# A change to a kernel

A Trainium2 kernel in raw Bass. Each change is traced through the code before it is run; then its result is given, and at the end why.

## The inputs

From the reference program:

~~~python
kernel_name = 'mk_gnn_resnorm_d2_gnn_r8_aa1f7c'
~~~

The reference program's inputs, by name, type and shape:

~~~text
x: float32 [6250, 128]
src: int32 [106250]
dst: int32 [106250]
edge_attr_20: float32 [106250, 20]
edge_weight: float32 [106250]
L0_gnn_W_in: float32 [128, 128]
L0_gnn_b_in: float32 [128]
L0_gnn_Wf1: float32 [20, 128]
L0_gnn_bf1: float32 [128]
L0_gnn_Wf2: float32 [128, 128]
L0_gnn_bf2: float32 [128]
L0_gnn_Wo1: float32 [128, 128]
L0_gnn_bo1: float32 [128]
L0_gnn_Wo2: float32 [128, 128]
L0_gnn_bo2: float32 [128]
L1_gnn_Wl1: float32 [128, 128]
L1_gnn_bl1: float32 [128]
L1_gnn_Wr1: float32 [128, 128]
L1_gnn_Wl2: float32 [128, 128]
L1_gnn_bl2: float32 [128]
L1_gnn_Wr2: float32 [128, 128]
~~~

## The kernel

This version passes the check below. Parts that the changes do not touch are left out, as marked.

~~~python
from contextlib import ExitStack
import numpy as np
import concourse.bass as bass
from concourse import mybir
F32 = mybir.dt.float32
BF16 = mybir.dt.bfloat16
I32 = mybir.dt.int32
ALU = mybir.AluOpType
ACT = mybir.ActivationFunctionType
AX = mybir.AxisListType
P = 128
LOG2 = float(np.log(2.0))
CAP = 20.0
EPS = 1e-5
def gnn_program(nc, x, src, dst, edge_attr, edge_weight, W_in, b_in, Wf1, bf1, Wf2, bf2, Wo1, bo1,
                Wo2, bo2, Wl1, bl1, Wr1, Wl2, bl2, Wr2, out):
    N, F = x.shape
    E, K = edge_attr.shape
    assert F == P
    T = -(-E // P)
    U = 8
    Q = -(-T // (4 * U)) * U
    NI = Q // U
    TP = 4 * Q
    NW = -(-N // P)
    GW = 7
    NG = NW // GW
    NP = NW * P
    AW = NP + P
    SL = -(-T // P)
    TC = SL * P
    FULLT = E // P
    REST = E - FULLT * P
    FULLQ = E // (4 * P)
    RESTQ = E - FULLQ * 4 * P
    C = 4
    assert NW == NG * GW and N % P and SL == GW and TC >= TP and REST and FULLQ == Q - 1 and C == 4
    def internal(name, shape, dt=F32):
        return nc.dram_tensor(name, shape, dt, kind="Internal").ap()
# ... lines 40 to 43 left out
    acc_dram = [[internal(f"acc_dram{l}_{j}", [AW, F]) for j in range(2 * C)] for l in range(3)]
    with ExitStack() as ctx:
        def sb(name, shape, dt=F32):
            return ctx.enter_context(nc.sbuf_tensor(name, shape, dt))
        def sem(name):
            return ctx.enter_context(nc.semaphore(name))
        x_sb = sb("x_sb", [P, NW, F])
        root = sb("root", [P, NP])
# ... lines 52 to 62 left out
        ident = sb("ident", [P, P])
# ... lines 64 to 68 left out
        wT = sb("wT", [P, 4, F])
# ... lines 70 to 79 left out
        eps_col = sb("eps_col", [P, 1])
        tail_col = sb("tail_col", [P, 3])
        NB = 5
# ... lines 83 to 104 left out
        lo_hot = sb("lo_hot", [P, 2, 4, P], BF16)
        hi_hot = sb("hi_hot", [P, 2, 4, NW], BF16)
        yv = sb("yv", [P, 2, GW, F])
        stats = sb("stats", [P, GW, 6])
        mv = sb("mv", [P, GW, 2])
        rs = sb("rs", [P, 4, GW])
        rcnt = sb("rcnt", [P, 2, NW])
        flat = ring[:, :, :, :].rearrange("p u j f -> p (u j f)")
        yT = rows[:, :, :, :].rearrange("p u j f -> p (u j f)")[:, 0:GW * F].rearrange("p (w f) -> p w f", f=F)
        gT = sums[:, :, :, :].rearrange("p b j f -> p (b j f)")[:, 0:GW * F]
        nS = act_buf[:, :, :].rearrange("p b c -> p (b c)")[:, 0:2 * GW * F].rearrange("p (b c) -> p b c", b=2)
        copies = [v[:, 0:C * GW * F].rearrange("p (k w f) -> p k w f", k=C, f=F) for v in (flat, aggT)]
        nT = aggT[:, 4 * GW * F:5 * GW * F]
        def te(v):
            return v.rearrange("p (s e) -> p s e", e=P)
# ... lines 120 to 129 left out
        ps = ctx.enter_context(nc.psum_tensor("ps", [P, 8, 512], F32))
        def wide(k):
            return ps[:, 2 * k:2 * k + 2, :].rearrange("p b c -> p (b c)")
        def windows(v):
            return v.rearrange("p (w f) -> p w f", f=F)
# ... lines 135 to 144 left out
        arrived = [sem(f"arrived{u}") for u in range(U)]
        windows_loaded = [sem(f"windows_loaded{u}") for u in range(U)]
        added = [[sem(f"added{b}_{j}") for j in range(C)] for b in range(2)]
        of_layers = {"stored0 stored1 y_done copies_loaded0 copies_loaded1 copies_summed agg_sb": (0, 1, 2),
                     "nt_psum nt_soft ssp out_psum sum_done": (0,),
                     "var_done rstd": (0, 2),
                     "rows_psum row_done": (1, 2),
                     "yt_psum yt_sb root_psum root_done": (0, 1)}
        node = [{n: sem(f"{n}_{l}") for ns, ls in of_layers.items() if l in ls for n in ns.split()} for l in range(3)]
        block = ctx.enter_context(nc.Block())
        STAGED = 2 * NI + 1
        def edge_steps(eng, skew, step):
            for u in range(U):
                step(0, u)
            with eng.Fori(1, NI) as i:
                for u in range(U):
                    step(i, u)
            for u in range(skew):
                step(NI, u)
        def back(i, u, k):
            d = u - k
            i, u = i + d // U, d % U
            if isinstance(i, int) and not 0 <= i < NI:
                return None
            return i, u, i * U + u
        def later(q, n):
            return not isinstance(q, int) or q >= n
        def wait_added(eng, k, v, q, base, ago, accumulators=range(C)):
            if base or later(q, 2 + 2 * ago):
                for j in accumulators:
                    eng.wait_ge(added[v % 2][j], 16 * (base // 2 + k * (U // 2) + v // 2 - ago))
        def load_firsts(eng, regs, q):
            eng.load(regs, first_row[0:1, bass.ds(4 * q, 4)])
            return [eng.snap(r, min_val=0, max_val=NP - P) for r in regs]
        def two_ways(eng, ordered, general, chain=(0,)):
            eng.wait_ge(s["flag_ready"], 1)
            way = eng.alloc_register("way")
            eng.load([way], flag[0:1, 0:1])
            with eng.If_eq(way, 1):
                before = chain[0]
                ordered()
            with eng.Else():
                if chain[0] != before:
                    chain[0] = before
                general()
        def all_stored(eng, n, extra=0):
            eng.wait_ge(n["stored0"], 16 * (NG - NG // 2 + extra))
            eng.wait_ge(n["stored1"], 16 * (NG // 2))
        @block.sync
        def _(sp):
# ... lines 195 to 198 left out
            def load_x(g):
                w0, w1 = g * GW, min((g + 1) * GW, NW - 1)
                sp.dma_start(x_sb[:, w0:w1, :], x[w0 * P:w1 * P, :].rearrange("(w p) f -> p w f", p=P)).then_inc(x_loaded[g], 16)
                if w1 < (g + 1) * GW:
                    sp.dma_start(x_sb[0:N - w1 * P, w1, :], x[w1 * P:N, :]).then_inc(x_loaded[g], 16)
            def load_te(v, d):
                t3 = te(v)
                sp.dma_start(t3[:, 0:SL - 1, :], d[0:whole * P].rearrange("(s t e) -> t s e", t=P, e=P)).then_inc(s["te_loads"], 16)
                sp.dma_start(t3[0:part, SL - 1, :], d[whole * P:FULLT * P].rearrange("(t e) -> t e", e=P)).then_inc(s["te_loads"], 16)
                sp.dma_start(t3[part:part + 1, SL - 1, 0:REST], d[FULLT * P:E].rearrange("(t e) -> t e", t=1)).then_inc(s["te_loads"], 16)
# ... lines 209 to 286 left out
            def general_edges(l):
                def step(i, u):
                    q = i * U + u
                    if u % 2 == 0:
                        if l == 0:
                            load_features(q, u)
                        load_keys(q, u, dst if l else src, l * Q)
                sp_steps(step)
            def store(l, h):
                n = node[l]
                w0 = h * GW
                sp.wait_ge(n["y_done"], h + 1)
                if l < 2:
                    target = (x1_dram, h1_dram)[l]
                    sp.dma_start(target[w0 * P:(w0 + GW) * P, :].rearrange("(w p) f -> p w f", p=P),
                                 x_sb[:, w0:w0 + GW, :] if l == 0 else yv[:, h % 2]).then_inc(n[f"stored{h % 2}"], 16)
                else:
                    full = min(GW, NW - 1 - w0)
                    sp.dma_start(out[w0 * P:(w0 + full) * P, :].rearrange("(w p) f -> p w f", p=P),
                                 yv[:, h % 2, 0:full, :]).then_inc(n[f"stored{h % 2}"], 16)
                    if full < GW:
                        sp.dma_start(out[(NW - 1) * P:N, :], yv[0:N - (NW - 1) * P, h % 2, full, :]).then_inc(n[f"stored{h % 2}"], 16)
            def node_traffic(l, summed):
                n = node[l]
                if summed:
                    for a in added[0] + added[1]:
                        sp.wait_ge(a, 16 * Q // 2 * (l + 1))
                for g in range(NG + 1):
                    if summed and g < NG:
                        for b in range(2):
                            if g:
                                sp.wait_ge(n["copies_summed"], 2 * g - 1 + b)
                            for k in range(C):
                                sp.dma_start(copies[b][:, k], acc_dram[l][C * b + k][g * GW * P:(g + 1) * GW * P, :]
                                             .rearrange("(w p) f -> p w f", p=P)).then_inc(n[f"copies_loaded{b}"], 16)
                    if g >= 1:
                        store(l, g - 1)
            def ordered():
                sp.wait_ge(s["h_stored"], 16 * NG)
                sp.wait_ge(s["zero_stored"], 16 * (2 * C + 1))
                sp.wait_ge(s["rel_stored"], 16)
                sp.wait_ge(s["first_ready"], 1)
                sp_steps(ordered0)
                node_traffic(0, True)
                node_traffic(1, False)
                node_traffic(2, False)
            def general():
                sp.wait_ge(s["zeroed"], 2)
                for a in acc_dram[1] + acc_dram[2]:
                    sp.dma_start(a.rearrange("(p w) f -> p (w f)", p=P), aggT[:, :]).then_inc(s["zero_stored"], 16)
                general_edges(0)
                node_traffic(0, True)
                general_edges(1)
                node_traffic(1, True)
                general_edges(2)
                node_traffic(2, True)
# ... lines 343 to 345 left out
        def _(pool):
            def const(ins):
                ins.then_inc(s["chainp"], 1)
                const.n += 1
                pool.wait_ge(s["chainp"], const.n)
# ... lines 351 to 365 left out
            def gather(table, i, u, ring_free, staged0):
                q = i * U + u
                if u % 4 == 0:
                    pool.wait_ge(s["idx_staged"], staged0 + 2 * i + u // 4 + 1)
                if later(q, U):
                    pool.wait_ge(ring_free[0], ring_free[1] + q - U + 1)
                pool.sem_inc(s["quads_begun"], 1)
                for j in range(4):
                    nc.gpsimd.indirect_dma_start(
                        out=ring[:, u, j, :], out_offset=None, in_=table[:, :],
                        in_offset=bass.IndirectOffsetOnAxis(ap=idx_stage[:, u // 4, 4 * (u % 4) + j:4 * (u % 4) + j + 1], axis=0),
                    ).then_inc(arrived[u], 16)
            def add(l, k, v, q, base):
                pool.wait_ge(s["add_idx_ready"], base + q + 1)
                pool.wait_ge(s["sums_sb"], base + q + 1)
                for j in range(C):
                    wait_added(pool, k, v, q, base, 0, [j])
                    pool.sem_inc(s["adds_begun"], 1)
                    nc.gpsimd.indirect_dma_start(
                        out=acc_dram[l][C * (v % 2) + j][:, :],
                        out_offset=bass.IndirectOffsetOnAxis(ap=add_idx[:, v % 4, j:j + 1], axis=0),
                        in_=sums[:, v % 4, j, :], in_offset=None, compute_op=ALU.add,
                    ).then_inc(added[v % 2][j], 16)
            def ordered():
                pool.wait_ge(s["zero_stored"], 16 * (2 * C + 1))
                edge_steps(pool, 0, lambda i, u: add(0, i, u, i * U + u, 0))
                for l, table in ((1, x1_dram), (2, h1_dram)):
                    all_stored(pool, node[l - 1])
                    edge_steps(pool, 0, lambda i, u: gather(table, i, u, (s[f"agg_ready{l}"], 0), STAGED * (l - 1)))
            def general():
                pool.wait_ge(s["zero_stored"], 16 * (6 * C + 1))
                pool.wait_ge(s["h_stored"], 16 * NG)
                for l, table in enumerate((h_dram, x1_dram, h1_dram)):
                    if l:
                        all_stored(pool, node[l - 1])
                    def step(i, u):
                        if back(i, u, 0):
                            gather(table, i, u, (s["sums_ready"], l * Q), STAGED * l)
                        c = back(i, u, 3)
                        if c:
                            add(l, *c, l * Q)
                    edge_steps(pool, 3, step)
            two_ways(pool, ordered, general)
        @block.scalar
        def _(act):
            chain = [0]
            def link(ins):
                chain[0] += 1
                ins.then_inc(s["chaina"], 1)
                act.wait_ge(s["chaina"], chain[0])
            for g in range(NG + 1):
                if g < NG:
                    act.wait_ge(s["xt_psum"], g + 1)
                    if g >= 1:
                        act.wait_ge(s["h_psum"], g)
                    nc.scalar.copy(xT, wide(g % 2)[:, 0:GW * P]).then_inc(s["xt_sb"], 1)
                if g >= 1:
                    act.wait_ge(s["h_psum"], g)
# ... lines 424 to 433 left out
            def stage(table, i, half, round0, seen0):
                if seen0 or later(i, 1):
                    for u in range(4 * half, 4 * half + 4):
                        act.wait_ge(arrived[u], 64 * (round0 + i))
                nc.scalar.copy(idx_stage[:, half, :], table[:, bass.ds(i * 32 + 16 * half, 16)]).then_inc(s["idx_staged"], 1)
            def stage_steps(table, round0, seen0):
                def step(i, u):
                    if u == 4:
                        stage(table, i + 1, 0, round0, seen0)
                    if u == 0 and later(i, 1):
                        stage(table, i, 1, round0, seen0)
                return step
# ... lines 446 to 466 left out
            def keep_sums(k, v, q, base):
                act.wait_ge(s["sums_ready"], base + q + 1)
                wait_added(act, k, v, q, base, 1)
                nc.scalar.copy(sums[:, v % 4], ps[:, 5 + v % 2, :].rearrange("p (j f) -> p j f", f=F)).then_inc(s["sums_sb"], 1)
# ... lines 471 to 482 left out
            def general_step(l):
                stages = stage_steps(src_idx if l else dst_idx, NI * l, l > 0)
                def step(i, u):
                    c = back(i, u, 4)
                    if c:
                        keep_sums(*c, l * Q)
                    if l == 0:
                        radial(i, u)
                    if back(i, u, 0):
                        stages(i, u)
                return step
            def node_phase(l, summed):
                n = node[l]
                for g in range(NG + 2):
                    if summed and g < NG:
                        act.wait_ge(n["copies_summed"], 2 * (g + 1))
                        if g >= 1:
                            act.wait_ge(n["nt_psum" if l == 0 else "rows_psum"], g)
                        nc.scalar.copy(gT, wide(1)[:, 0:GW * F]).then_inc(n["agg_sb"], 1)
                    if l == 0 and g < NG:
                        act.wait_ge(n["nt_psum"], g + 1)
                        if g >= 1:
                            act.wait_ge(n["ssp"], g)
                        v = wide(2)[:, 0:GW * F]
                        link(nc.scalar.activation(nT, v, ACT.Relu, bias=cap_bo1[:, :], scale=-1.0))
                        link(nc.scalar.activation(nT, nT, ACT.Exp, bias=cap_col[:, :], scale=-1.0))
                        nc.scalar.activation(nT, nT, ACT.Ln, bias=half_col[:, :], scale=0.5).then_inc(n["nt_soft"], 1)
                    h = g - 1
                    if l != 1 and 0 <= h < NG:
                        act.wait_ge(n["var_done"], h + 1)
                        link(nc.scalar.activation(rs[:, 0, :], mv[:, :, 1], ACT.Ln, bias=eps_col[:, :]))
                        nc.scalar.activation(rs[:, 1, :], rs[:, 0, :], ACT.Exp, scale=-0.5).then_inc(n["rstd"], 1)
                    h = g - 2
                    if l < 2 and h >= 0:
                        act.wait_ge(n["yt_psum"], h + 1)
                        if h >= 1:
                            act.wait_ge(n["root_psum"], h)
                        nc.scalar.copy(yT.rearrange("p w f -> p (w f)"), wide(1)[:, 0:GW * F]).then_inc(n["yt_sb"], 1)
                        act.wait_ge(n["root_psum"], h + 1)
                        nc.scalar.copy(root[:, h * GW * F:(h + 1) * GW * F], wide(3)[:, 0:GW * F]).then_inc(n["root_done"], 1)
            def ordered():
                act.wait_ge(s["te_sb"], 4)
                edge_steps(act, 5, ordered0)
                stage(src_idx, 0, 0, 0, False)
                stage(src_idx, 0, 1, 0, False)
                node_phase(0, True)
                edge_steps(act, 0, stage_steps(src_idx, 0, False))
                next_first(1)
                node_phase(1, False)
                edge_steps(act, 0, stage_steps(src_idx, NI, True))
                node_phase(2, False)
            def next_first(rounds):
                for half in range(2):
                    for u in range(4 * half, 4 * half + 4):
                        act.wait_ge(arrived[u], 64 * NI * rounds)
                    act.wait_ge(s["idx_staged"], STAGED * rounds + half)
                    nc.scalar.copy(idx_stage[:, half, :], src_idx[:, 16 * half:16 * half + 16]).then_inc(s["idx_staged"], 1)
            def general():
                act.wait_ge(s["te_sb"], 4)
                stage(dst_idx, 0, 0, 0, False)
                stage(dst_idx, 0, 1, 0, False)
                edge_steps(act, 4, general_step(0))
                next_first(1)
                node_phase(0, True)
                edge_steps(act, 4, general_step(1))
                next_first(2)
                node_phase(1, True)
                edge_steps(act, 4, general_step(2))
                node_phase(2, True)
            two_ways(act, ordered, general, chain)
        @block.vector
        def _(dve):
            chain = [0]
            def then_chain(ins):
                chain[0] += 1
                ins.then_inc(s["chainv"], 1)
            def link(ins):
                then_chain(ins)
                dve.wait_ge(s["chainv"], chain[0])
            nc.vector.memset(x_sb[:, NW - 1, :], 0.0).then_inc(s["x_pad"], 1)
            nc.vector.memset(aggT[:, :], 0.0).then_inc(s["zeroed"], 1)
            for t, value in ((cap_col[:, :], CAP), (half_col[:, :], 0.5), (eps_col[:, :], EPS), (ones3[:, :], 1.0), (fT[:, :, :], 1.0)):
# ... lines 565 to 604 left out
            def end_with_minus_one(t):
                link(nc.vector.tensor_scalar(t[:, FULLT:FULLT + 1], t[:, FULLT:FULLT + 1], tail_col[:, 0:1], tail_col[:, 1:2], ALU.mult, ALU.add))
                link(nc.vector.memset(t[:, FULLT + 1:TC], -1.0))
            def make_spare(col):
                link(nc.vector.tensor_scalar(spare[:, :], col[:, :], -1.0, tail_col[:, 2:3], ALU.mult, ALU.add))
# ... lines 610 to 652 left out
            def messages(v, q, rows_at):
                dve.wait_ge(s["z2_ready"], q + 1)
                for j in range(4):
                    xj = rows_at[:, j, :]
                    ins = nc.vector.scalar_tensor_tensor(xj, ps[:, 3 + v % 2, j * P:(j + 1) * P],
                                                         weight[:, bass.ds(4 * q + j, 1)], xj, ALU.mult, ALU.mult)
                ins.then_inc(s["x_ready"], 1)
# ... lines 660 to 677 left out
            def histogram(v, q, table_lo, table_hi):
                if later(q, 2):
                    dve.wait_ge(s["hist_used"], q - 1)
                for j in range(4):
                    nc.vector.tensor_scalar(lo_hot[:, v % 2, j, :], iota_row[:, :], table_lo[:, bass.ds(4 * q + j, 1)], None, ALU.is_equal)
                    ins = nc.vector.tensor_scalar(hi_hot[:, v % 2, j, :], iota_row[:, 0:NW], table_hi[:, bass.ds(4 * q + j, 1)], None, ALU.is_equal)
                ins.then_inc(s["hist_ready"], 1)
            def counts():
                dve.wait_ge(s["hist_used"], Q)
                link(nc.vector.tensor_scalar(rcnt[:, 0, :], ps[:, 7, 0:NW], 1.0, None, ALU.max))
                nc.vector.reciprocal(rcnt[:, 1, :], rcnt[:, 0, :]).then_inc(s["cnt_ready"], 1)
                dve.wait_ge(s["cnt_ready"], 1)
            dve_regs = [dve.alloc_register(f"dve_first{j}") for j in range(4)]
            def ordered12(l):
                hot_ready, agg_ready, acc_done = s[f"hot_ready{l}"], s[f"agg_ready{l}"], s[f"acc_done{l}"]
                def step(i, u):
                    c = back(i, u, 0)
                    if c:
                        _, v, q = c
                        if later(q, 2):
                            dve.wait_ge(agg_ready, q - 1)
                        for j in range(4):
                            ins = nc.vector.tensor_scalar(hot[:, v % 2, j, :], iota_row[:, :], slot[:, bass.ds(4 * q + j, 1)],
                                                          None, ALU.is_equal)
                        ins.then_inc(hot_ready, 1)
                        if l == 1:
                            histogram(v, q, dst_lo, dst_hi)
                    c = back(i, u, 1)
                    if c:
                        _, v, q = c
                        firsts = load_firsts(dve, dve_regs, q)
                        dve.wait_ge(agg_ready, q + 1)
                        for j in range(4):
                            if j or later(q, 1):
                                dve.wait_ge(acc_done, 4 * q + j)
                            a = aggT[:, bass.ds(firsts[j], P)]
                            nc.vector.tensor_tensor(a, ps[:, 5 + v % 2, j * P:(j + 1) * P], a, ALU.add).then_inc(acc_done, 1)
                edge_steps(dve, 1, step)
            def norm(n, h, yw, dest):
                for j in range(GW):
                    ins = nc.vector.bn_stats(stats[:, j, :], yw[:, j, :])
                link(ins)
                for j in range(GW):
                    ins = nc.vector.bn_aggr(mv[:, j, :], stats[:, j, :])
                ins.then_inc(n["var_done"], 1)
                dve.wait_ge(n["rstd"], h + 1)
                r = rs[:, 1, :]
                link(nc.vector.tensor_tensor(rs[:, 2, :], r, r, ALU.mult))
                link(nc.vector.scalar_tensor_tensor(rs[:, 3, :], mv[:, :, 1], EPS, rs[:, 2, :], ALU.add, ALU.mult))
                link(nc.vector.tensor_scalar(rs[:, 3, :], rs[:, 3, :], -0.5, 1.5, ALU.mult, ALU.add))
                link(nc.vector.tensor_tensor(rs[:, 2, :], r, rs[:, 3, :], ALU.mult))
                for j in range(GW):
                    ins = nc.vector.tensor_scalar(dest[:, j, :], yw[:, j, :], mv[:, j, 0:1], rs[:, 2, j:j + 1],
                                                  ALU.subtract, ALU.mult)
                ins.then_inc(n["y_done"], 1)
                dve.wait_ge(n["y_done"], h + 1)
            def node_phase0():
                n = node[0]
                for g in range(NG + 1):
                    if g < NG:
                        dve.wait_ge(n["nt_soft"], g + 1)
                        if g >= 2:
                            dve.wait_ge(n["out_psum"], g - 1)
                        nc.vector.scalar_tensor_tensor(nS[:, g % 2, :], wide(2)[:, 0:GW * F], bo1_log2[:, :], nT,
                                                       ALU.add, ALU.max).then_inc(n["ssp"], 1)
                    h = g - 1
                    if h >= 0:
                        xw, yw = x_sb[:, h * GW:(h + 1) * GW, :], yv[:, h % 2]
                        dve.wait_ge(n["out_psum"], h + 1)
                        nc.vector.tensor_tensor(yw, windows(wide(0)[:, 0:GW * F]), xw, ALU.add).then_inc(n["sum_done"], 1)
                        dve.wait_ge(n["sum_done"], h + 1)
                        norm(n, h, yw, xw)
            def node_phase(l):
                n = node[l]
                for h in range(NG):
                    xw, yw = x_sb[:, h * GW:(h + 1) * GW, :], yv[:, h % 2]
                    dve.wait_ge(n["rows_psum"], h + 1)
                    if h >= 2:
                        dve.wait_ge(n[f"stored{h % 2}"], 16 * (h // 2))
                        if l == 1:
                            dve.wait_ge(n["yt_psum"], h - 1)
                    for j in range(GW):
                        w = h * GW + j
                        ins = nc.vector.scalar_tensor_tensor(yw[:, j, :], wide(2 * (h % 2))[:, j * F:(j + 1) * F], rcnt[:, 1, w:w + 1],
                                                             root[:, w * F:(w + 1) * F], ALU.mult, ALU.add)
                    ins.then_inc(n["row_done"], 1)
                    dve.wait_ge(n["row_done"], h + 1)
                    if l == 1:
                        nc.vector.tensor_scalar(yw, yw, 0.0, None, ALU.max).then_inc(n["y_done"], 1)
                    else:
                        link(nc.vector.scalar_tensor_tensor(yw, yw, 0.0, xw, ALU.max, ALU.add))
                        norm(n, h, yw, yw)
            def clear_agg(l):
                dve.wait_ge(node[l]["rows_psum" if l else "copies_summed"], NG if l else 2 * NG)
                if l == 0:
                    dve.wait_ge(node[0]["ssp"], NG)
                nc.vector.memset(aggT[:, :], 0.0).then_inc(s[f"agg_clear{l + 1}"], 1)
                dve.wait_ge(s[f"agg_clear{l + 1}"], 1)
            def ordered():
                late_tables()
                edge_steps(dve, 3, ordered0)
                node_phase0()
                clear_agg(0)
                ordered12(1)
                counts()
                node_phase(1)
                clear_agg(1)
                ordered12(2)
                node_phase(2)
            def general():
                dve.wait_ge(s["h_stored"], 16 * NG)
                nc.vector.memset(aggT[:, :], 0.0).then_inc(s["zeroed"], 1)
                late_tables()
                general_edges(0)
                node_phase0()
                make_spare(dst_col)
                general_edges(1)
                counts()
                node_phase(1)
                general_edges(2)
                node_phase(2)
            def general_edges(l):
                def step(i, u):
                    if l == 0:
                        ssp(i, u)
                    c = back(i, u, 2)
                    if c:
                        k, v, q = c
                        equal_keys(k, v, q, dst_col if l else src_col, l * Q)
                        if l == 1:
                            histogram(v, q, dst_lo, dst_hi)
                        if l == 0:
                            dve.wait_ge(arrived[v], 64 * (k + 1))
                            messages(v, q, ring[:, v])
                edge_steps(dve, 2, step)
            two_ways(dve, ordered, general, chain)
        @block.tensor
        def _(pe):
            def bias(out_ap, n):
                c = out_ap.shape[-1]
                for b in range(0, c, 512):
                    w = min(512, c - b)
                    nc.tensor.matmul(out_ap[:, b:b + w], ones3[:, :],
                                     brow[:, n, :, :].rearrange("r a f -> r (a f)")[:, 0:w],
                                     start=True, stop=False, skip_group_check=True)
# ... lines 823 to 916 left out
            def count(v, q):
                pe.wait_ge(s["hist_ready"], q + 1)
                for j in range(4):
                    ins = nc.tensor.matmul(ps[:, 7, 0:NW], lo_hot[:, v % 2, j, :], hi_hot[:, v % 2, j, :],
                                           start=not later(q, 1) and j == 0, stop=False, skip_group_check=True)
                ins.then_inc(s["hist_used"], 1)
            def ordered12(l):
                hot_ready, agg_ready, acc_done = s[f"hot_ready{l}"], s[f"agg_ready{l}"], s[f"acc_done{l}"]
                def step(i, u):
                    q = i * U + u
                    pe.wait_ge(hot_ready, q + 1)
                    if later(q, 2):
                        pe.wait_ge(acc_done, 4 * (q - 1))
                    pe.wait_ge(arrived[u], 64 * (NI * (l - 1) + i + 1))
                    for j in range(4):
                        ins = nc.tensor.matmul(ps[:, 5 + u % 2, j * P:(j + 1) * P], ring[:, u, j, :], hot[:, u % 2, j, :],
                                               start=True, stop=True)
                    ins.then_inc(agg_ready, 1)
                    if l == 1:
                        count(u, q)
                edge_steps(pe, 0, step)
                pe.wait_ge(acc_done, TP)
            def general_edges(l):
                def step(i, u):
                    if l == 0:
                        radial(i, u)
                    c = back(i, u, 3)
                    if c:
                        k, v, q = c
                        if l == 0:
                            pe.wait_ge(s["x_ready"], q + 1)
                        else:
                            pe.wait_ge(arrived[v], 64 * (NI * l + k + 1))
                        if l == 1:
                            count(v, q)
                        sum_keys(v, q, l * Q, ring[:, v])
                edge_steps(pe, 3, step)
            def node_phase(l, summed):
                n = node[l]
                for g in range(NG + 2):
                    if summed and g < NG:
                        if g >= 1:
                            pe.wait_ge(n["agg_sb"], g)
                        if l < 2 and g >= 3:
                            pe.wait_ge(n["yt_sb"], g - 2)
                        for b in range(2):
                            pe.wait_ge(n[f"copies_loaded{b}"], 16 * C * (g + 1))
                            for j in range(GW):
                                for k in range(C):
                                    ins = nc.tensor.matmul(wide(1)[:, j * P:(j + 1) * P], copies[b][:, k, j, :], ident[:, :],
                                                           start=b == 0 and k == 0 and j % 4 == 0, stop=b == 1 and k == C - 1,
                                                           skip_group_check=True)
                            ins.then_inc(n["copies_summed"], 1)
                        pe.wait_ge(n["agg_sb"], g + 1)
                    if l == 0 and g < NG:
                        if g >= 1:
# ... lines 973 to 991 left out
                            ins = nc.tensor.matmul(wide(0)[:, j * F:(j + 1) * F], nS[:, h % 2, j * P:(j + 1) * P], wo2[:, :],
                                                   start=False, stop=True, skip_group_check=True)
                        ins.then_inc(n["out_psum"], 1)
                    h = g - 2
                    if l < 2 and h >= 0:
                        pe.wait_ge(n["y_done"], h + 1)
                        if h >= 1:
                            pe.wait_ge(n["yt_sb"], h)
                        if summed:
                            pe.wait_ge(n["agg_sb"], min(g + 1, NG))
                        for j in range(GW):
                            y = x_sb[:, h * GW + j, :] if l == 0 else yv[:, h % 2, j, :]
                            ins = nc.tensor.transpose(wide(1)[:, j * P:(j + 1) * P], y, ident[:, :])
                        ins.then_inc(n["yt_psum"], 1)
                        pe.wait_ge(n["yt_sb"], h + 1)
                        if h >= 1:
                            pe.wait_ge(n["root_done"], h)
                        if l == 1:
                            pe.wait_ge(s["cnt_ready"], 1)
                        bias(wide(3)[:, 0:GW * F], 3 + l)
                        for j in range(GW):
                            ins = nc.tensor.matmul(wide(3)[:, j * F:(j + 1) * F], yT[:, j, :], wT[:, 1 + 2 * l, :],
                                                   start=False, stop=True, skip_group_check=True)
                        ins.then_inc(n["root_psum"], 1)
                if l < 2:
                    pe.wait_ge(n["root_done"], NG)
            def ordered():
                edge_steps(pe, 4, ordered0)
                node_phase(0, True)
                ordered12(1)
                node_phase(1, False)
                ordered12(2)
                node_phase(2, False)
            def general():
                for l in range(3):
                    general_edges(l)
                    node_phase(l, True)
            two_ways(pe, ordered, general)
_INS = ["x", "src", "dst", "edge_attr_20", "edge_weight"] + [f"L0_gnn_{n}" for n in (
    "W_in", "b_in", "Wf1", "bf1", "Wf2", "bf2", "Wo1", "bo1", "Wo2", "bo2")] + [
    f"L1_gnn_{n}" for n in ("Wl1", "bl1", "Wr1", "Wl2", "bl2", "Wr2")]
def kernel(**inputs):
# ... lines 1034 to 1037 left out
    for name in _INS:
        a = np.ascontiguousarray(inputs[name])
        arrays[f"in_{name}"] = a
        args.append(nc.dram_tensor(f"in_{name}", a.shape, mybir.dt.from_np(a.dtype), kind="ExternalInput").ap())
    shape = inputs["x"].shape
    args.append(nc.dram_tensor("out_0", shape, F32, kind="ExternalOutput").ap())
# ... lines 1044 to 1047 left out
~~~

## The check

Each version is built for the chip and then run in the instruction-level simulator with its race detector on. The run must end, and the outputs must be finite and agree with the reference within bounds. A version can fail by a data race, a semaphore race, a deadlock, NaN or inf, wrong values, a read of memory that it has not written, or a refusal by the build. The simulator fills memory that was never written with NaN and refuses most reads of bytes that still belong to an earlier tile. The race detector takes semaphore waits and drains, with what follows from them, as order. Queue order serves between TensorE's matmuls and transposes, except in the row-tile case below; on another engine it does not order a compute instruction's write after an earlier compute instruction's read, whatever the distance. It also counts as data races, when nothing orders them, two engines on one PSUM bank and 32-partition quadrant, reads included; two matmuls from different row tiles of one tiling mode into one bank and quadrant; and two Pool instructions in which different Q7 cores both read or both write the same 16 partitions, the cores being counted from each operand's start partition. A wait on an engine's compute instruction covers its earlier compute instructions. Most reads of SBUF or PSUM bytes last written under another tensor's name are refused, padding included.

## Change 1, to the kernel above

~~~diff
--- before.py
+++ after.py
@@ -105,9 +105,9 @@
         lo_hot = sb("lo_hot", [P, 2, 4, P], BF16)
         hi_hot = sb("hi_hot", [P, 2, 4, NW], BF16)
         yv = sb("yv", [P, 2, GW, F])
-        stats = sb("stats", [P, GW, 6])
-        mv = sb("mv", [P, GW, 2])
-        rs = sb("rs", [P, 4, GW])
+        stats = sb("stats", [P, NW, 6])
+        mv = sb("mv", [P, NW, 2])
+        rs = sb("rs", [P, 4, NW])
         rcnt = sb("rcnt", [P, 2, NW])
         flat = ring[:, :, :, :].rearrange("p u j f -> p (u j f)")
         yT = rows[:, :, :, :].rearrange("p u j f -> p (u j f)")[:, 0:GW * F].rearrange("p (w f) -> p w f", f=F)
@@ -145,11 +145,12 @@
         arrived = [sem(f"arrived{u}") for u in range(U)]
         windows_loaded = [sem(f"windows_loaded{u}") for u in range(U)]
         added = [[sem(f"added{b}_{j}") for j in range(C)] for b in range(2)]
-        of_layers = {"stored0 stored1 y_done copies_loaded0 copies_loaded1 copies_summed agg_sb": (0, 1, 2),
+        of_layers = {"stored0 stored1 copies_loaded0 copies_loaded1 copies_summed agg_sb": (0, 1, 2),
                      "nt_psum nt_soft ssp out_psum sum_done": (0,),
                      "var_done rstd": (0, 2),
+                     "scale_done out_done0 out_done1": (2,),
                      "rows_psum row_done": (1, 2),
-                     "yt_psum yt_sb root_psum root_done": (0, 1)}
+                     "y_done yt_psum yt_sb root_psum root_done": (0, 1)}
         node = [{n: sem(f"{n}_{l}") for ns, ls in of_layers.items() if l in ls for n in ns.split()} for l in range(3)]
         block = ctx.enter_context(nc.Block())
         STAGED = 2 * NI + 1
@@ -187,6 +188,11 @@
                 if chain[0] != before:
                     chain[0] = before
                 general()
+        def normalise(eng, h):
+            for w in range(h * GW, (h + 1) * GW):
+                y = root[:, w * F:(w + 1) * F]
+                ins = eng.tensor_scalar(y, y, mv[:, w, 0:1], rs[:, 2, w:w + 1], ALU.subtract, ALU.mult)
+            return ins
         def all_stored(eng, n, extra=0):
             eng.wait_ge(n["stored0"], 16 * (NG - NG // 2 + extra))
             eng.wait_ge(n["stored1"], 16 * (NG // 2))
@@ -295,31 +301,39 @@
             def store(l, h):
                 n = node[l]
                 w0 = h * GW
-                sp.wait_ge(n["y_done"], h + 1)
+                if l == 2:
+                    sp.wait_ge(n[f"out_done{h % 2}"], h // 2 + 1)
+                else:
+                    sp.wait_ge(n["y_done"], h + 1)
+                rows_out = (x_sb[:, :, :], windows(root[:, :]), windows(root[:, :]))[l]
                 if l < 2:
                     target = (x1_dram, h1_dram)[l]
                     sp.dma_start(target[w0 * P:(w0 + GW) * P, :].rearrange("(w p) f -> p w f", p=P),
-                                 x_sb[:, w0:w0 + GW, :] if l == 0 else yv[:, h % 2]).then_inc(n[f"stored{h % 2}"], 16)
+                                 rows_out[:, w0:w0 + GW, :]).then_inc(n[f"stored{h % 2}"], 16)
                 else:
                     full = min(GW, NW - 1 - w0)
                     sp.dma_start(out[w0 * P:(w0 + full) * P, :].rearrange("(w p) f -> p w f", p=P),
-                                 yv[:, h % 2, 0:full, :]).then_inc(n[f"stored{h % 2}"], 16)
+                                 rows_out[:, w0:w0 + full, :]).then_inc(n[f"stored{h % 2}"], 16)
                     if full < GW:
-                        sp.dma_start(out[(NW - 1) * P:N, :], yv[0:N - (NW - 1) * P, h % 2, full, :]).then_inc(n[f"stored{h % 2}"], 16)
+                        sp.dma_start(out[(NW - 1) * P:N, :], rows_out[0:N - (NW - 1) * P, w0 + full, :]).then_inc(n[f"stored{h % 2}"], 16)
+            def load_copies(l, g):
+                n = node[l]
+                for b in range(2):
+                    if g:
+                        sp.wait_ge(n["copies_summed"], 2 * g - 1 + b)
+                    for k in range(C):
+                        sp.dma_start(copies[b][:, k], acc_dram[l][C * b + k][g * GW * P:(g + 1) * GW * P, :]
+                                     .rearrange("(w p) f -> p w f", p=P)).then_inc(n[f"copies_loaded{b}"], 16)
             def node_traffic(l, summed):
                 n = node[l]
                 if summed:
                     for a in added[0] + added[1]:
                         sp.wait_ge(a, 16 * Q // 2 * (l + 1))
+                    load_copies(l, 0)
                 for g in range(NG + 1):
-                    if summed and g < NG:
-                        for b in range(2):
-                            if g:
-                                sp.wait_ge(n["copies_summed"], 2 * g - 1 + b)
-                            for k in range(C):
-                                sp.dma_start(copies[b][:, k], acc_dram[l][C * b + k][g * GW * P:(g + 1) * GW * P, :]
-                                             .rearrange("(w p) f -> p w f", p=P)).then_inc(n[f"copies_loaded{b}"], 16)
-                    if g >= 1:
+                    if summed and g + 1 < NG:
+                        load_copies(l, g + 1)
+                    if g:
                         store(l, g - 1)
             def ordered():
                 sp.wait_ge(s["h_stored"], 16 * NG)
@@ -386,12 +400,18 @@
                         out_offset=bass.IndirectOffsetOnAxis(ap=add_idx[:, v % 4, j:j + 1], axis=0),
                         in_=sums[:, v % 4, j, :], in_offset=None, compute_op=ALU.add,
                     ).then_inc(added[v % 2][j], 16)
+            def normalise_odd_groups():
+                n = node[2]
+                pool.wait_ge(n["scale_done"], 1)
+                for h in range(1, NG, 2):
+                    normalise(nc.gpsimd, h).then_inc(n["out_done1"], 1)
             def ordered():
                 pool.wait_ge(s["zero_stored"], 16 * (2 * C + 1))
                 edge_steps(pool, 0, lambda i, u: add(0, i, u, i * U + u, 0))
                 for l, table in ((1, x1_dram), (2, h1_dram)):
                     all_stored(pool, node[l - 1])
                     edge_steps(pool, 0, lambda i, u: gather(table, i, u, (s[f"agg_ready{l}"], 0), STAGED * (l - 1)))
+                normalise_odd_groups()
             def general():
                 pool.wait_ge(s["zero_stored"], 16 * (6 * C + 1))
                 pool.wait_ge(s["h_stored"], 16 * NG)
@@ -405,6 +425,7 @@
                         if c:
                             add(l, *c, l * Q)
                     edge_steps(pool, 3, step)
+                normalise_odd_groups()
             two_ways(pool, ordered, general)
         @block.scalar
         def _(act):
@@ -493,7 +514,7 @@
                 return step
             def node_phase(l, summed):
                 n = node[l]
-                for g in range(NG + 2):
+                for g in range(NG + 1):
                     if summed and g < NG:
                         act.wait_ge(n["copies_summed"], 2 * (g + 1))
                         if g >= 1:
@@ -508,27 +529,36 @@
                         link(nc.scalar.activation(nT, nT, ACT.Exp, bias=cap_col[:, :], scale=-1.0))
                         nc.scalar.activation(nT, nT, ACT.Ln, bias=half_col[:, :], scale=0.5).then_inc(n["nt_soft"], 1)
                     h = g - 1
-                    if l != 1 and 0 <= h < NG:
-                        act.wait_ge(n["var_done"], h + 1)
-                        link(nc.scalar.activation(rs[:, 0, :], mv[:, :, 1], ACT.Ln, bias=eps_col[:, :]))
-                        nc.scalar.activation(rs[:, 1, :], rs[:, 0, :], ACT.Exp, scale=-0.5).then_inc(n["rstd"], 1)
-                    h = g - 2
-                    if l < 2 and h >= 0:
-                        act.wait_ge(n["yt_psum"], h + 1)
-                        if h >= 1:
-                            act.wait_ge(n["root_psum"], h)
-                        nc.scalar.copy(yT.rearrange("p w f -> p (w f)"), wide(1)[:, 0:GW * F]).then_inc(n["yt_sb"], 1)
-                        act.wait_ge(n["root_psum"], h + 1)
-                        nc.scalar.copy(root[:, h * GW * F:(h + 1) * GW * F], wide(3)[:, 0:GW * F]).then_inc(n["root_done"], 1)
+                    if l == 0 and h >= 0:
+                        inverse_deviation(n, h, GW)
+                if l == 2:
+                    inverse_deviation(n, NG - 1, NW)
+            def inverse_deviation(n, h, c):
+                act.wait_ge(n["var_done"], h + 1)
+                link(nc.scalar.activation(rs[:, 0, 0:c], mv[:, 0:c, 1], ACT.Ln, bias=eps_col[:, :]))
+                nc.scalar.activation(rs[:, 1, 0:c], rs[:, 0, 0:c], ACT.Exp, scale=-0.5).then_inc(n["rstd"], 1)
+            def roots(l):
+                n = node[l]
+                for h in range(NG):
+                    act.wait_ge(n["yt_psum"], h + 1)
+                    if h >= 1:
+                        act.wait_ge(n["root_psum"], h)
+                    nc.scalar.copy(yT.rearrange("p w f -> p (w f)"), wide(1)[:, 0:GW * F]).then_inc(n["yt_sb"], 1)
+                    act.wait_ge(n["root_psum"], h + 1)
+                    if l == 1 and h == 0:
+                        all_stored(act, n)
+                    nc.scalar.copy(root[:, h * GW * F:(h + 1) * GW * F], wide(3)[:, 0:GW * F]).then_inc(n["root_done"], 1)
             def ordered():
                 act.wait_ge(s["te_sb"], 4)
                 edge_steps(act, 5, ordered0)
                 stage(src_idx, 0, 0, 0, False)
                 stage(src_idx, 0, 1, 0, False)
                 node_phase(0, True)
+                roots(0)
                 edge_steps(act, 0, stage_steps(src_idx, 0, False))
                 next_first(1)
                 node_phase(1, False)
+                roots(1)
                 edge_steps(act, 0, stage_steps(src_idx, NI, True))
                 node_phase(2, False)
             def next_first(rounds):
@@ -544,9 +574,11 @@
                 edge_steps(act, 4, general_step(0))
                 next_first(1)
                 node_phase(0, True)
+                roots(0)
                 edge_steps(act, 4, general_step(1))
                 next_first(2)
                 node_phase(1, True)
+                roots(1)
                 edge_steps(act, 4, general_step(2))
                 node_phase(2, True)
             two_ways(act, ordered, general, chain)
@@ -713,24 +745,19 @@
                             a = aggT[:, bass.ds(firsts[j], P)]
                             nc.vector.tensor_tensor(a, ps[:, 5 + v % 2, j * P:(j + 1) * P], a, ALU.add).then_inc(acc_done, 1)
                 edge_steps(dve, 1, step)
-            def norm(n, h, yw, dest):
+            def moments(yw, w0):
                 for j in range(GW):
-                    ins = nc.vector.bn_stats(stats[:, j, :], yw[:, j, :])
+                    ins = nc.vector.bn_stats(stats[:, w0 + j, :], yw[:, j, :])
                 link(ins)
                 for j in range(GW):
-                    ins = nc.vector.bn_aggr(mv[:, j, :], stats[:, j, :])
-                ins.then_inc(n["var_done"], 1)
-                dve.wait_ge(n["rstd"], h + 1)
-                r = rs[:, 1, :]
-                link(nc.vector.tensor_tensor(rs[:, 2, :], r, r, ALU.mult))
-                link(nc.vector.scalar_tensor_tensor(rs[:, 3, :], mv[:, :, 1], EPS, rs[:, 2, :], ALU.add, ALU.mult))
-                link(nc.vector.tensor_scalar(rs[:, 3, :], rs[:, 3, :], -0.5, 1.5, ALU.mult, ALU.add))
-                link(nc.vector.tensor_tensor(rs[:, 2, :], r, rs[:, 3, :], ALU.mult))
-                for j in range(GW):
-                    ins = nc.vector.tensor_scalar(dest[:, j, :], yw[:, j, :], mv[:, j, 0:1], rs[:, 2, j:j + 1],
-                                                  ALU.subtract, ALU.mult)
-                ins.then_inc(n["y_done"], 1)
-                dve.wait_ge(n["y_done"], h + 1)
+                    ins = nc.vector.bn_aggr(mv[:, w0 + j, :], stats[:, w0 + j, :])
+                return ins
+            def newton(c):
+                r = rs[:, 1, 0:c]
+                link(nc.vector.tensor_tensor(rs[:, 2, 0:c], r, r, ALU.mult))
+                link(nc.vector.scalar_tensor_tensor(rs[:, 3, 0:c], mv[:, 0:c, 1], EPS, rs[:, 2, 0:c], ALU.add, ALU.mult))
+                link(nc.vector.tensor_scalar(rs[:, 3, 0:c], rs[:, 3, 0:c], -0.5, 1.5, ALU.mult, ALU.add))
+                return nc.vector.tensor_tensor(rs[:, 2, 0:c], r, rs[:, 3, 0:c], ALU.mult)
             def node_phase0():
                 n = node[0]
                 for g in range(NG + 1):
@@ -746,27 +773,36 @@
                         dve.wait_ge(n["out_psum"], h + 1)
                         nc.vector.tensor_tensor(yw, windows(wide(0)[:, 0:GW * F]), xw, ALU.add).then_inc(n["sum_done"], 1)
                         dve.wait_ge(n["sum_done"], h + 1)
-                        norm(n, h, yw, xw)
+                        moments(yw, 0).then_inc(n["var_done"], 1)
+                        dve.wait_ge(n["rstd"], h + 1)
+                        link(newton(GW))
+                        for j in range(GW):
+                            ins = nc.vector.tensor_scalar(xw[:, j, :], yw[:, j, :], mv[:, j, 0:1], rs[:, 2, j:j + 1],
+                                                          ALU.subtract, ALU.mult)
+                        ins.then_inc(n["y_done"], 1)
+                        dve.wait_ge(n["y_done"], h + 1)
             def node_phase(l):
                 n = node[l]
                 for h in range(NG):
-                    xw, yw = x_sb[:, h * GW:(h + 1) * GW, :], yv[:, h % 2]
+                    yw = windows(root[:, h * GW * F:(h + 1) * GW * F])
                     dve.wait_ge(n["rows_psum"], h + 1)
-                    if h >= 2:
-                        dve.wait_ge(n[f"stored{h % 2}"], 16 * (h // 2))
-                        if l == 1:
-                            dve.wait_ge(n["yt_psum"], h - 1)
                     for j in range(GW):
                         w = h * GW + j
                         ins = nc.vector.scalar_tensor_tensor(yw[:, j, :], wide(2 * (h % 2))[:, j * F:(j + 1) * F], rcnt[:, 1, w:w + 1],
-                                                             root[:, w * F:(w + 1) * F], ALU.mult, ALU.add)
+                                                             yw[:, j, :], ALU.mult, ALU.add)
                     ins.then_inc(n["row_done"], 1)
                     dve.wait_ge(n["row_done"], h + 1)
                     if l == 1:
                         nc.vector.tensor_scalar(yw, yw, 0.0, None, ALU.max).then_inc(n["y_done"], 1)
                     else:
-                        link(nc.vector.scalar_tensor_tensor(yw, yw, 0.0, xw, ALU.max, ALU.add))
-                        norm(n, h, yw, yw)
+                        link(nc.vector.scalar_tensor_tensor(yw, yw, 0.0, x_sb[:, h * GW:(h + 1) * GW, :], ALU.max, ALU.add))
+                        moments(yw, h * GW).then_inc(n["var_done"], 1)
+                if l == 2:
+                    dve.wait_ge(n["rstd"], 1)
+                    newton(NW).then_inc(n["scale_done"], 1)
+                    dve.wait_ge(n["scale_done"], 1)
+                    for h in range(0, NG, 2):
+                        normalise(nc.vector, h).then_inc(n["out_done0"], 1)
             def clear_agg(l):
                 dve.wait_ge(node[l]["rows_psum" if l else "copies_summed"], NG if l else 2 * NG)
                 if l == 0:
@@ -953,12 +989,10 @@
                 edge_steps(pe, 3, step)
             def node_phase(l, summed):
                 n = node[l]
-                for g in range(NG + 2):
+                for g in range(NG + 1):
                     if summed and g < NG:
                         if g >= 1:
                             pe.wait_ge(n["agg_sb"], g)
-                        if l < 2 and g >= 3:
-                            pe.wait_ge(n["yt_sb"], g - 2)
                         for b in range(2):
                             pe.wait_ge(n[f"copies_loaded{b}"], 16 * C * (g + 1))
                             for j in range(GW):
@@ -992,40 +1026,45 @@
                             ins = nc.tensor.matmul(wide(0)[:, j * F:(j + 1) * F], nS[:, h % 2, j * P:(j + 1) * P], wo2[:, :],
                                                    start=False, stop=True, skip_group_check=True)
                         ins.then_inc(n["out_psum"], 1)
-                    h = g - 2
-                    if l < 2 and h >= 0:
-                        pe.wait_ge(n["y_done"], h + 1)
-                        if h >= 1:
-                            pe.wait_ge(n["yt_sb"], h)
-                        if summed:
-                            pe.wait_ge(n["agg_sb"], min(g + 1, NG))
-                        for j in range(GW):
-                            y = x_sb[:, h * GW + j, :] if l == 0 else yv[:, h % 2, j, :]
-                            ins = nc.tensor.transpose(wide(1)[:, j * P:(j + 1) * P], y, ident[:, :])
-                        ins.then_inc(n["yt_psum"], 1)
-                        pe.wait_ge(n["yt_sb"], h + 1)
-                        if h >= 1:
-                            pe.wait_ge(n["root_done"], h)
-                        if l == 1:
-                            pe.wait_ge(s["cnt_ready"], 1)
-                        bias(wide(3)[:, 0:GW * F], 3 + l)
-                        for j in range(GW):
-                            ins = nc.tensor.matmul(wide(3)[:, j * F:(j + 1) * F], yT[:, j, :], wT[:, 1 + 2 * l, :],
-                                                   start=False, stop=True, skip_group_check=True)
-                        ins.then_inc(n["root_psum"], 1)
-                if l < 2:
-                    pe.wait_ge(n["root_done"], NG)
+            def roots(l, summed):
+                n = node[l]
+                if summed:
+                    pe.wait_ge(n["agg_sb"], NG)
+                for h in range(NG):
+                    pe.wait_ge(n["y_done"], h + 1)
+                    if h >= 1:
+                        pe.wait_ge(n["yt_sb"], h)
+                    for j in range(GW):
+                        w = h * GW + j
+                        y = x_sb[:, w, :] if l == 0 else root[:, w * F:(w + 1) * F]
+                        ins = nc.tensor.transpose(wide(1)[:, j * P:(j + 1) * P], y, ident[:, :])
+                    ins.then_inc(n["yt_psum"], 1)
+                    pe.wait_ge(n["yt_sb"], h + 1)
+                    if h >= 1:
+                        pe.wait_ge(n["root_done"], h)
+                    if l == 1:
+                        pe.wait_ge(s["cnt_ready"], 1)
+                    bias(wide(3)[:, 0:GW * F], 3 + l)
+                    for j in range(GW):
+                        ins = nc.tensor.matmul(wide(3)[:, j * F:(j + 1) * F], yT[:, j, :], wT[:, 1 + 2 * l, :],
+                                               start=False, stop=True, skip_group_check=True)
+                    ins.then_inc(n["root_psum"], 1)
+                pe.wait_ge(n["root_done"], NG)
             def ordered():
                 edge_steps(pe, 4, ordered0)
                 node_phase(0, True)
+                roots(0, True)
                 ordered12(1)
                 node_phase(1, False)
+                roots(1, False)
                 ordered12(2)
                 node_phase(2, False)
             def general():
                 for l in range(3):
                     general_edges(l)
                     node_phase(l, True)
+                    if l < 2:
+                        roots(l, True)
             two_ways(pe, ordered, general)
 _INS = ["x", "src", "dst", "edge_attr_20", "edge_weight"] + [f"L0_gnn_{n}" for n in (
     "W_in", "b_in", "Wf1", "bf1", "Wf2", "bf2", "Wo1", "bo1", "Wo2", "bo2")] + [
~~~

### Trace

1. Hunks in order.
 - `stats`, `mv`, `rs` grow from GW=7 to NW columns.
 - Semaphores: `y_done` kept for layers 0 and 1; `scale_done`, `out_done0`, `out_done1` added for layer 2.
 - New `normalise(eng, h)`: in-place on `root`, scalars from `mv` and `rs`.
 - SP `store`: sources are `x_sb`, `root`, `root`; layer 2 waits `out_done`. `load_copies` is split out and runs two groups ahead of the stores.
 - Pool: `normalise_odd_groups` after the edge work on both ways.
 - ACT: loop shortened to NG+1, `inverse_deviation` factored out, `roots(l)` moved after the phase, with `all_stored` for layer 1.
 - DVE: `norm` split into `moments` and `newton`; layers 1 and 2 work in place in `root`; layer 2 normalises once at the end.
 - PE: root work moved to `roots(l, summed)`; the `yt_sb` wait inside the sums is removed.

2. Sizes and names. Growth per partition is (NW-7)*(24+8+16) bytes, 48 per extra window; at a few dozen windows that is two or three KiB. The SBUF total cannot be formed, since many allocations are left out. NW = NG*GW, so `mv[:, w0 + j, :]` with w0 = h*7 covers 0..NW-1 exactly. Every remaining printed use of `y_done` is for layer 0 or 1. Among the names used by the layer 2 code, `var_done rstd scale_done out_done0 out_done1 rows_psum row_done` all exist there.

3. SP loads ahead. Can it starve? `load_copies(l, 0)` runs first; at g=0, group 1 waits `copies_summed` 2*1-1+b, that is 1 then 2: the two sums of group 0. At g=1, group 2 waits 3 and 4 before `store(l, 0)`. At g=NG-1 no load remains and store NG-2 goes; g=NG stores the last. In layers 0 and 1, PE's sum of group g needs loads of g, already issued, and `agg_sb` g. Does anything on that path need a store? DVE's old `stored` wait is removed, and ACT's `all_stored` comes only after its whole node phase. No cycle in layers 0 and 1. The count `16 * C * (g + 1)` cannot be met by the next group's DMAs, because those are issued only after the matching sum, itself issued after that wait.

4. Layer 0 pipeline. ACT at g: gT copy, nT, then `inverse_deviation(n, g-1, GW)`. DVE at g: ssp for g, then needs `out_psum` g and `rstd` g. PE at g gives nt_psum g+1 and, as the printed `out_psum` tail with h-based indices suggests, out of group g-1; the middle of that block is left out. ACT's iteration g requires only nt of g and ssp g, plus `var_done` g. At g=NG all do just the trailing group. Reuse of `mv[:,0:7]`: DVE waits `y_done` h+1 before the next group, and had waited `rstd` h+1, so ACT's reads are over. ACT's next write of `rs[:,0]` waits `var_done` h+2, which follows those waits.

5. Roots of layer 0. Does a transpose hit `wide(1)`, banks 2 and 3, while ACT reads sums there? `pe.wait_ge(n["agg_sb"], NG)` closes it. For h=1 onward, `yt_sb` h protects `wide(1)` and `root_done` h protects `wide(3)`, banks 6 and 7. ACT's yT rewrite waits `root_psum` h. The removed `yt_sb` wait in the sums guarded interleaved transposes that no longer exist. At the end `root_done` NG is waited before `ordered12(1)` writes banks 5 to 7; DVE's reads of banks 4 and 5 are covered by `y_done` NG.

6. DVE runs on while roots(0) works. `clear_agg(0)` waits `copies_summed` 2*NG and `ssp` NG; roots use `x_sb`, `yT`, `root` and `wT`, none in `aggT`. On the general way, `equal_keys`, `load_keys` and their targets are left out, so any aliasing there cannot be judged.

7. Layer 1 in place. DVE reads and writes `root` of group h. Is ACT's write of it finished? PE waited `root_done` NG before layer 1's edges, and `rows_psum` h+1 comes from PE later. The multiply-add names one view as in1 and out, the same addresses; `row_done` is waited before the relu. SP stores from `root` after `y_done`.

8. ACT then overwrites `root` in roots(1). Two readers matter: PE's transposes, covered by `yt_psum` h+1, and the store DMAs. `if l == 1 and h == 0: all_stored(act, n)` waits the full totals: 16 times the even groups and 16 times the odd ones. The Trainium skill's DMA page warns that partial counts of a shared semaphore do not show which transfer landed; here the totals leave no such doubt. Could that wait hang? The stores need `y_done` 1..NG, which need rows of all groups; PE issues those before roots, and ACT's node phase is behind it. It closes. PE's root matmul to bank 7 follows DVE's count read by `cnt_ready`.

9. Layer 2. For h=0, a middle h and NG-1: link on the relu-add, `bn_stats`, link, `bn_aggr` with `var_done`. Columns differ by h, so nothing is reused. ACT waits `var_done` NG, then reads all NW variances; link; Exp raises `rstd` to 1. DVE waits 1, which carries its own earlier aggregates through ACT. `newton` has three links, and its last write raises `scale_done`. All of `rs[:, 2, 0:NW]` is then written.

10. Pool against DVE. Pool waits `scale_done` 1, which covers DVE's earlier writes of `root` and `mv` and its `bn_stats` reads. DVE waits the same value and takes even groups, Pool odd: disjoint columns of `root`, shared reads only. All operands are SBUF fp32 from partition 0, so each Q7 core stays on its own 16 partitions; the Trainium skill's GPSIMD page makes only other cores' partitions a hazard between Pool instructions. The pointer scalars are [P, 1] fp32.

11. Final stores. h=0 waits `out_done0` 1, h=1 `out_done1` 1, h=2 `out_done0` 2; each semaphore has one producer, and each increment sits on the seventh instruction, covering the six before. The partial last window is read as `rows_out[0:..., w0 + full, :]`, within `root`. No later writer of `root` exists.

12. Branch bookkeeping. `chain` is threaded through `link`, and `two_ways` resets it for the second way; the new links use the same helper. The semaphore count rises by two.

13. No fault follows from the printed lines on the ordered way. The riskiest new access is ACT's overwrite of `root` in roots(1) while layer 1 stores read it, closed by `all_stored(act, n)`; next is Pool's normalisation, closed by `scale_done`. Residual risk lies in unseen SBUF totals and unseen node-phase waits. The forecast is a pass.

Verdict before the run: it passes the check (chance of passing: 82 in 100).

### Result

The version passed the check.

## Why change 1 passed

A near version failed with a semaphore race:

~~~text
SemaphoreRace: Activation (I-5320) waits for semaphore $221 stored0_1 >= 16, which can be met by SP (I-1175) (incremented it to 16) and also by SP (I-1187) (incremented it to 64): on hardware the wait may pass after either.
~~~

From that version to this one:

~~~diff
--- before.py
+++ after.py
@@ -546,6 +546,6 @@
                     nc.scalar.copy(yT.rearrange("p w f -> p (w f)"), wide(1)[:, 0:GW * F]).then_inc(n["yt_sb"], 1)
                     act.wait_ge(n["root_psum"], h + 1)
-                    if l == 1:
-                        act.wait_ge(n[f"stored{h % 2}"], 16 * (h // 2 + 1))
+                    if l == 1 and h == 0:
+                        all_stored(act, n)
                     nc.scalar.copy(root[:, h * GW * F:(h + 1) * GW * F], wide(3)[:, 0:GW * F]).then_inc(n["root_done"], 1)
             def ordered():
~~~

The risk is in layer 1, where `roots(1)` on the Activation engine overwrites `root` while SP's store DMAs read it. `if l == 1 and h == 0:` with `all_stored(act, n)` holds the first overwrite until both store semaphores reach their layer totals, `16 * (NG - NG // 2)` and `16 * (NG // 2)`. Each total needs every increment, so only one outcome can meet the wait.

The near version waited per group, `16 * (h // 2 + 1)`. Its message says `stored0_1 >= 16` can be met by I-1175 (to 16) and by I-1187 (to 64). At 16 per store, 64 is the fourth even store. On the ordered way SP holds a layer 1 store back only by `y_done`, so several even stores can be in flight on one semaphore, and parts of later ones can fill the 16.

The deciding rule is on the skill's DMA page: two DMAs in flight on one semaphore can satisfy a partial count before the first has landed. The message agrees. On a chip the likely harm is a stored row overwritten before it is read; not run.

The kernel before the change also used partial counts, `16 * (h // 2)`, but DVE waited on them before producing the next group of that parity, so one store per semaphore was in flight.

The trace in hindsight. The forecast was right. Step 8 decided it: it found the overwrite of `root`, took the wait as full totals, cited the partial-count warning and showed that the wait cannot hang.

Step 4 is false in "requires only nt of g and ssp g, plus `var_done` g": the summed phase also waits `copies_summed` 2*(g+1). This does not change its conclusion.

Step 4 also rested on left-out PE lines and a guess about `out_psum`. Step 6 left the general way's aliasing open, and step 2 guessed at "a few dozen windows". The pass settles that the build accepts the sizes, and that the checker found no fault on the way its inputs take; the other way and the chip stay open.

To carry over. When a buffer stored by several DMAs is later overwritten, check whether more than one DMA per semaphore can be in flight; if so, a wait below the full total shows which stores have finished only where each increment it does not count is ordered after the wait or after the increments it counts.
